# A change to a kernel

A Trainium2 kernel in raw Bass. Each change is traced through the code before it is run; then its result is given, and at the end why.

## The inputs

The reference program's inputs, by name, type and shape:

~~~text
x: float32 [4, 2048, 512]
ctx_1024: float32 [4, 77, 512]
g_xattn: float32 [1]
g_ffn: float32 [1]
L0_ffn_W: float32 [512, 512]
L0_ffn_b: float32 [512]
L0_ffn_lora_down: float32 [4, 100]
L0_ffn_lora_up: float32 [50, 4]
L0_ffn_down_aux: float32 [100, 512]
L0_ffn_up_aux: float32 [512, 50]
~~~

## The kernel

This version passes the check below. Parts that the changes do not touch are left out, as marked.

~~~python
from contextlib import ExitStack
import concourse.bass as bass
from concourse import mybir
F32 = mybir.dt.float32
F32R = mybir.dt.float32r
ALU = mybir.AluOpType
ACT = mybir.ActivationFunctionType
AX = mybir.AxisListType
P = 128
EPS = 1e-5
XRING = 8
UNIT = 2
ORING = 4
TRING = 4
YRING = 3
def build_kernel(nc, x, xt_in, ctx_in, W, b, low_in, low_out, out):
    B, S, D = x.shape
    V = ctx_in.shape[1]
    LR = low_in.shape[1] - D
    U = low_out.shape[0]
    LQ = 32
    KC = D // P
    TB = S // P
    T = B * TB
    HB = XRING
    STATS, ROWS, CENTRE, TURN, PRODUCT, TAKE, SWITCH = HB, HB + 1, HB + 2, HB + 3, HB + 4, HB + 5, 2 * HB - 1
    H = D // 2
    VP = V + 1
    Q = P // 2
    R = VP - Q
    K0 = 96 + R
    DMAS = 5
    FIRST = DMAS + 1
    TAIL = 48
    PACK = (VP, V + TAIL, 2 * V - TAIL)
    BY = 16
    assert TB == 2 * HB and VP + R <= 96 and D == 512 and B == 4 and TAIL % BY == 0 and V <= PACK[2] <= PACK[1] <= P
    x_units = x.rearrange("b (u p n) d -> (b u) p n d", p=P, n=UNIT)
    out_units = out.rearrange("b (u p n) d -> (b u) p n d", p=P, n=UNIT)
    with ExitStack() as stack:
        def sb(name, shape, dt=F32):
            return stack.enter_context(nc.sbuf_tensor(name, shape, dt))
        def ps(name, shape, dt=F32):
            return stack.enter_context(nc.psum_tensor(name, shape, dt))
        def sem(name):
            return stack.enter_context(nc.semaphore(name))
        ident = sb("ident", [P, P])
        b_row = sb("b_row", [P, D])
        tg = sb("tg", [P, 2])
        tg_row = sb("tg_row", [P, 1])
        half_neg = sb("half_neg", [P, 2])
        eps = sb("eps", [P, 2])
        bias_g = sb("bias_g", [P, D])
        low_in_sb = sb("low_in_sb", [low_in.shape[0], LR + D])
        low_out_sb = sb("low_out_sb", [U, LR + D])
        up_st = sb("up_st", [LR, D], F32R)
        dn_st = sb("dn_st", [LR, D], F32R)
        w_all = sb("w_all", [P, 2 + KC * D])
        w_part = w_all[:, 2:2 + KC * D].rearrange("p (c o i) -> p c o i", c=KC, o=KC)
        wc = sb("wc", [P, KC, 2, D + VP], F32R)
        c_rows = sb("c_rows", [P, D])
        c_bn = sb("c_bn", [P, 6])
        c_mv = sb("c_mv", [P, 2])
        c_cent = sb("c_cent", [P, D])
        ct = sb("ct", [P, 2, 2, KC, P], F32R)
        v_hi = sb("v_hi", [P, 2 * D], F32R)
        v_lo = sb("v_lo", [P, 2 * D], F32R)
        stacks = sb("stacks", [P, 2, 2, 2 * D], F32R)
        x_sb = sb("x_sb", [P, XRING, D])
        xt_raw = sb("xt_raw", [P, XRING // UNIT, UNIT, KC, P])
        xT = sb("xT", [P, TRING, 2, KC, P], F32R)
        bn = sb("bn", [P, 2, 6])
        stat = sb("stat", [P, 4, 3])
        stat_eps = sb("stat_eps", [P, 4, 2])
        rs = sb("rs", [P, 4, 2])
        s_max = sb("s_max", [P, 2])
        neg_max = sb("neg_max", [P, 2])
        expd = sb("expd", [P, 2, Q + V - 1])
        e_sum = sb("e_sum", [P, 2])
        e_inv = sb("e_inv", [P, 2])
        p_ext = sb("p_ext", [P, 2, 1 + 2 * V])
        pT = sb("pT", [P, 2, 2, P], F32R)
        x1 = sb("x1", [P, 2, D])
        x1_sum = sb("x1_sum", [P, 2])
        x1_nmean = sb("x1_nmean", [P, 2])
        squares = sb("squares", [P, 2, D])
        x1_bias = sb("x1_bias", [P, 4, D])
        o_sb = sb("o_sb", [P, ORING, D])
        y_ps = ps("y_ps", [P, YRING, 2, D])
        a_ps = ps("a_ps", [P, D])
        c_ps = ps("c_ps", [P, D])
        ct_all = c_ps[:, :].rearrange("p (c v) -> p c v", c=KC)
        def ct_ps(n):
            return ct_all[:, :, 0:PACK[n]]
        def ct_part(n, part):
            return ct[:, n % 2, part, :, 0:PACK[n]]
        def y_half(k, h):
            return y_ps[:, k % YRING, h, :]
        def y_both(k):
            return y_ps[:, k % YRING, :, 0:H]
        def scores(k):
            return y_half(k, 1)[:, H:H + V]
        def p_transposed(k):
            if k >= T - 2:
                return c_ps[:, (k - T + 2) * P:(k - T + 3) * P]
            return y_half(k, 0)[:, H:H + P]
        def twice(k):
            e = expd[:, k % 2, 0:1]
            return bass.AP(tensor=e.tensor, offset=e.offset, ap=[e.ap[0], [Q - 1, 2], [1, V]])
        def cw_ps(n):
            return a_ps[0:VP, :] if n == 0 else c_ps[0:PACK[n], :]
        def up_bank():
            return y_ps[0:LR, 0, 0, :]
        def w_bank(c):
            return y_ps[:, 1 + c // 2, c % 2, :]
        ld_x = [sem(f"ld_x{i}") for i in range(XRING // UNIT)]
        st_o = [sem(f"st_o{i}") for i in range(ORING // UNIT)]
        ld_w = [sem(f"ld_w{i}") for i in range(KC)]
        ld_b, ld_in, ld_out, ld_ctx = (sem(n) for n in ("ld_b", "ld_in", "ld_out", "ld_ctx"))
        zeroed, ident_ok, tg_ok, biasg_ok = (sem(n) for n in ("zeroed", "ident_ok", "tg_ok", "biasg_ok"))
# ... lines 121 to 125 left out
        c_cols, cw_mm, v_hi_ok, v_lo_ok = (sem(n) for n in ("c_cols", "cw_mm", "v_hi_ok", "v_lo_ok"))
        stacked = [sem(f"stacked{i}") for i in range(2)]
        ld_xt = [sem(f"ld_xt{i}") for i in range(XRING // UNIT)]
        xh_ready, xl_ready, x_done = (sem(n) for n in ("xh_ready", "xl_ready", "x_done"))
        bn_ok, mv_ready, rs_own, rs_ready = (sem(n) for n in ("bn_ok", "mv_ready", "rs_own", "rs_ready"))
        max_own, nmax_ready, exp_done, inv_ready, p_ready = (
            sem(n) for n in ("max_own", "nmax_ready", "exp_done", "inv_ready", "p_ready"))
        expd_ok, x0_hi, first_hi, first_lo = (sem(n) for n in ("expd_ok", "x0_hi", "first_hi", "first_lo"))
        s_ready, pt_ready, pT_hi, pT_lo, a_ready, y_ready = (
            sem(n) for n in ("s_ready", "pt_ready", "pT_hi", "pT_lo", "a_ready", "y_ready"))
        last_x1b_ready = sem("last_x1b_ready")
        x1_ready, nmean_ready, var1_ready, x1b_ready, out_ready = (
            sem(n) for n in ("x1_ready", "nmean_ready", "var1_ready", "x1b_ready", "out_ready"))
        def all_tiles(step, prep, until=T + 1):
            for t in range(until):
                step(t, t)
                if t % TB >= HB and t < T - 2 * TB:
                    prep(t // TB + 1, t % TB)
        def switches(t, k):
            return t % TB == k and t < T - TB
        def packs(t, k):
            return t % TB == k and t < T - 2 * TB
        def columns_done(n):
            return 2 * n + 2 + (2 if n >= 2 else 0)
        def real(t):
            return 0 <= t < T
        def first(t, n):
            return t < n
        def x_landed(eng, t, k):
            eng.wait_ge(ld_x[k % XRING // UNIT], 16 * (unit_turn(t, k, XRING) + 1))
        def xt_landed(eng, t, k):
            if t == 0:
                eng.wait_ge(ld_first_xt, 16)
            else:
                eng.wait_ge(ld_xt[k % XRING // UNIT], 16 * (unit_turn(t, k, XRING) + 1))
        def stack_landed(n):
            return 16 * (FIRST, DMAS + 2, FIRST + 3 + DMAS + 1, 2 * DMAS + 2)[n]
        def unit_turn(t, k, ring):
            return t // ring
# ... lines 165 to 169 left out
        def _(sp):
# ... lines 171 to 185 left out
            def stack_hi(n, at, cols):
                lead = 1 if n else 0
                copy(n, slice(lead, VP), 0, v_hi, at, cols)
                copy(n, slice(96, K0), 0, v_hi, at + Q - lead, cols)
                copy(n, slice(lead, Q), 1, v_hi, at, cols)
            def stack_lo(n, at, cols):
                lead = 1 if n else 0
                copy(n, slice(VP, VP + R), 0, v_lo, at + Q - lead, cols)
                copy(n, slice(Q + lead, P), 1, v_lo, at, cols)
# ... lines 195 to 222 left out
            def unit(u):
                o, i, later = u % (ORING // UNIT), u % (XRING // UNIT), u + XRING // UNIT
                sp.wait_ge(out_ready, UNIT * u + UNIT)
                sp.dma_start(out_units[u].rearrange("p n d -> p (n d)"),
                             o_sb[:, UNIT * o:UNIT * o + UNIT, :].rearrange("p n d -> p (n d)")).then_inc(st_o[o], 16)
                if later < T // UNIT:
                    load_x(later, i)
                    sp.wait_ge(xl_ready, UNIT * u + UNIT)
                    load_xt(later, i)
# ... lines 232 to 252 left out
            NU = TB // UNIT
            for u in range(B * NU - 1):
                n, k = u // NU, u % NU
                if n < 2 and k == 1:
                    sp.wait_ge(v_lo_ok, 2 * n + 2)
                    load_ctx(n + 1)
                if n == 0 and k == 0:
# ... lines 260 to 264 left out
                if n == 1 and k == 1:
                    sp.wait_ge(y_ready, TB)
                    stack_head(2)
                if n == 1 and k == NU - 2:
                    rows_cast(2)
                    stack_rest(2)
                if n == 2 and k == 1:
                    sp.wait_ge(y_ready, 2 * TB)
                    stack_hi(3, V - TAIL, slice(0, 2 * D))
                    stack_lo(3, V - TAIL, slice(0, 2 * D))
                unit(u)
            for n in range(UNIT):
                t = T - UNIT + n
                sp.wait_ge(out_ready, t + 1)
                sp.dma_start(out_units[T // UNIT - 1][:, n, :], o_sb[:, t % ORING, :]).then_inc(st_o[-1], 16)
            for i, s in enumerate(st_o):
                sp.wait_ge(s, 16 * (T // ORING) + (16 * (UNIT - 1) if i == len(st_o) - 1 else 0))
        @block.gpsimd
        def _(pool):
            pool.memset(ident[:, :], 0.0).then_inc(ident_ok, 1)
            pool.memset(half_neg[:, :], -0.5).then_inc(ident_ok, 1)
            pool.memset(eps[:, :], EPS).then_inc(ident_ok, 1)
            pool.wait_ge(ident_ok, 3)
            pool.affine_select(out=ident[:, :], in_=ident[:, :], compare_op=ALU.not_equal, fill=1.0,
                               base=0, pattern=[[-1, P]], channel_multiplier=1).then_inc(ident_ok, 1)
            pool.memset(c_rows[0:1, :], 0.0).then_inc(row0_ok, 1)
            pool.memset(stacks[:, :, 0, :].bitcast(F32), 0.0).then_inc(zeroed, 1)
            pool.memset(wc[:, :, :, D + V:D + VP].bitcast(F32), 0.0).then_inc(zeroed, 1)
            def x_lo(t, k):
                if t == 0:
                    pool.wait_ge(x0_hi, 1)
                else:
                    pool.wait_ge(xh_ready, t)
                pool.tensor_tensor(xT[:, k % TRING, 1, :, :], xt_raw[:, k % XRING // UNIT, k % UNIT, :, :],
                                   xT[:, k % TRING, 0, :, :].bitcast(F32), ALU.subtract).then_inc(xl_ready, 1)
            def step(t, k):
                if real(t - 1) and real(t):
                    j, q = (k - 1) % 2, (k - 1) % 4
                    if first(t - 1, 1):
                        pool.wait_ge(biasg_ok, 1)
                    pool.wait_ge(x1_ready, t)
                    if not first(t, 5):
                        pool.wait_ge(out_ready, t - 4)
                    pool.tensor_tensor(x1_bias[:, q, :], x1[:, j, :], bias_g[:, :], ALU.add).then_inc(x1b_ready, 1)
                if not real(t):
                    if real(t + 2):
                        x_lo(t + 2, k + 2)
                q, a, b = (k + 2) % 4, 0 if real(t + 2) else 1, 2 if real(t - 1) else 1
                if real(t - 1):
                    pool.wait_ge(var1_ready, t)
                if real(t + 2):
                    pool.wait_ge(mv_ready, t + 3)
                pool.tensor_tensor(stat_eps[:, q, a:b], stat[:, q, 1 + a:1 + b], eps[:, a:b], ALU.add).then_inc(rs_own, 1)
                pool.wait_ge(rs_own, t + 3)
                pool.tensor_tensor(rs[:, q, a:b], stat_eps[:, q, a:b], half_neg[:, a:b], ALU.pow).then_inc(rs_ready, 1)
                if real(t) and real(t + 2):
                    x_lo(t + 2, k + 2)
            def prep(n, k):
                pass
            xt_landed(pool, 0, 0)
            pool.tensor_copy(xT[:, 0, 0, :, :], xt_raw[:, 0, 0, :, :]).then_inc(x0_hi, 1)
            for k in (-2, -1):
                step(k, k)
            pool.wait_ge(ld_b, 16)
            pool.tensor_scalar(bias_g[:, :], b_row[:, 0:D], tg[:, 1:2], None, ALU.mult).then_inc(biasg_ok, 1)
            all_tiles(step, prep)
        @block.scalar
        def _(act):
            act.dma_start(c_rows[1:VP, :], ctx_in[0]).then_inc(ld_ctx, 16)
            act.dma_start(low_out_sb[:, :], low_out).then_inc(ld_out, 16)
            load_w(act, 1)
            act.dma_start(xt_raw[:, 0, 0, :, :].rearrange("p c r -> p (c r)"), xt_in[0, :, 0:D]).then_inc(ld_first_xt, 16)
            def ctx_rows_hi(n):
                act.wait_ge(ld_ctx, 32 * n + 16)
                if n == 0:
                    act.wait_ge(row0_ok, 1)
                    act.wait_ge(tg_ok, 1)
                else:
                    act.wait_ge(stacked[(n - 1) % 2], stack_landed(n - 1))
                if n == 2:
                    act.wait_ge(stacked[0], 16 * (FIRST + 3))
                act.activation(v_hi[0:PACK[n], 0:D], c_rows[0:PACK[n], :], ACT.Copy, scale=tg[0:PACK[n], 0:1]).then_inc(v_hi_ok, 1)
            def ctx_product_hi(n):
                act.wait_ge(cw_mm, n + 1)
                act.activation(v_hi[0:PACK[n], D:2 * D], cw_ps(n), ACT.Copy, scale=tg[0:PACK[n], 0:1]).then_inc(v_hi_ok, 1)
            def prep(n, k):
                if k == TURN:
                    act.wait_ge(c_tr, n + 1)
                    act.activation(ct_part(n, 0), ct_ps(n), ACT.Copy).then_inc(ct_hi_ok, 1)
            def ctx_columns(n):
                act.wait_ge(s_ready, TB * n)
                act.wait_ge(ct_lo_ok, min(n, 2) + 1)
                for part in range(2):
                    if n == 2:
                        act.activation(wc[:, :, part, D:D + TAIL], ct[:, 1, part, :, V:V + TAIL].bitcast(F32), ACT.Copy)\
                            .then_inc(c_cols, 1)
                        act.activation(wc[:, :, part, D + TAIL:D + V], ct[:, 0, part, :, 0:V - TAIL].bitcast(F32), ACT.Copy)\
                            .then_inc(c_cols, 1)
                    else:
                        at = 0 if n == 1 else V - TAIL
                        act.activation(wc[:, :, part, D:D + V], ct[:, n % 2 if n == 1 else 0, part, :, at:at + V].bitcast(F32),
                                       ACT.Copy).then_inc(c_cols, 1)
            def x_hi(t, k):
                xt_landed(act, t, k)
                if not first(t, TRING):
                    act.wait_ge(x_done, t - TRING + 1)
                act.activation(xT[:, k % TRING, 0, :, :], xt_raw[:, k % XRING // UNIT, k % UNIT, :, :], ACT.Copy)\
                    .then_inc(xh_ready, 1)
            def p_hi(t, k):
                act.wait_ge(pt_ready, t + 1)
                act.activation(pT[0:96, k % 2, 0, :], p_transposed(k)[0:96, :], ACT.Copy).then_inc(pT_hi, 1)
                act.activation(pT[Q:P, k % 2, 1, :], p_transposed(k)[0:Q, :], ACT.Copy).then_inc(pT_hi, 1)
            def exponents(t, k):
                j = k % 2
                act.wait_ge(nmax_ready, t + 1)
                if first(t, 1):
                    act.wait_ge(expd_ok, 1)
                act.activation(expd[:, j, 0:V], scores(k), ACT.Exp, bias=neg_max[:, j:j + 1],
                               scale=rs[:, k % 4, 0:1], accum_out=e_sum[:, j:j + 1]).then_inc(exp_done, 1)
            def probabilities(t, k):
                j = k % 2
                act.wait_ge(inv_ready, t + 1)
                act.activation(p_ext[:, j, 1:1 + 2 * V].rearrange("p (a v) -> p a v", a=2), twice(k), ACT.Copy,
                               scale=e_inv[:, j:j + 1]).then_inc(p_ready, 1)
            def variance(t, k):
                s = (k + 3) % 4
                act.wait_ge(nmean_ready, t + 1)
                act.activation(squares[:, k % 2, :], x1[:, k % 2, :], ACT.Square, bias=x1_nmean[:, k % 2:k % 2 + 1],
                               scale=D ** -0.5, accum_out=stat[:, s, 2:3]).then_inc(var1_ready, 1)
            def first_product_hi():
                act.wait_ge(cw_mm, 1)
                act.wait_ge(zeroed, 1)
                act.wait_ge(row_gate_ok, 1)
                act.activation(stacks[0:VP, 0, 0, D:2 * D], cw_ps(0), ACT.Copy, scale=tg_row[0:VP, 0:1]).then_inc(first_hi, 1)
            def first_product_copies():
                act.wait_ge(first_hi, 1)
                act.activation(stacks[0:Q, 0, 1, D:2 * D], stacks[0:Q, 0, 0, D:2 * D].bitcast(F32), ACT.Copy)\
                    .then_inc(first_hi, 1)
                act.activation(stacks[96:K0, 0, 0, D:2 * D], stacks[Q:VP, 0, 0, D:2 * D].bitcast(F32), ACT.Copy)\
                    .then_inc(first_hi, 1)
            def step(t, k):
                if real(t - 1):
                    p_hi(t - 1, k - 1)
                if t == T:
                    variance(t - 2, k - 2)
                if switches(t, SWITCH):
                    ctx_columns(t // TB + 1)
                if real(t):
                    exponents(t, k)
                if t == 0:
                    first_product_hi()
                if real(t):
                    probabilities(t, k)
                if t == 0:
                    first_product_copies()
                if real(t + 2):
                    x_hi(t + 2, k + 2)
                if real(t - 1) and t != T - 1:
                    variance(t - 1, k - 1)
                if packs(t, STATS):
                    ctx_rows_hi(t // TB + 1)
                if packs(t, TAKE):
                    ctx_product_hi(t // TB + 1)
            act.wait_ge(low_mm, 1)
            act.activation(dn_st[:, :], a_ps[0:LR, :], ACT.Copy).then_inc(dn_hi_ok, 1)
            act.wait_ge(low_mm, 2)
            act.activation(up_st[:, :], up_bank(), ACT.Copy).then_inc(up_hi_ok, 1)
            prep(0, TURN)
            act.wait_ge(ct_hi_ok, 1)
            act.activation(wc[:, :, 0, D:D + V], ct_part(0, 0)[:, :, 1:VP].bitcast(F32), ACT.Copy).then_inc(c_cols, 1)
            act.wait_ge(ld_w[0], 16)
            act.activation(tg[:, :], w_all[:, 0:2], ACT.Tanh).then_inc(tg_ok, 1)
            act.wait_ge(tg_ok, 1)
            act.activation(tg_row[:, :], tg[:, 0:1], ACT.Copy).then_inc(row_gate, 1)
            for c in range(KC):
                act.wait_ge(w_tr, c + 1)
                act.activation(wc[:, c, 0, 0:D], w_bank(c), ACT.Copy, scale=tg[:, 1:2]).then_inc(w_hi_ok, 1)
            ctx_rows_hi(0)
            x_hi(1, 1)
            all_tiles(step, prep)
        @block.tensor
        def _(pe):
            def stay_busy(count):
                for _ in range(count):
                    pe.matmul(y_ps[:, 0, 1, 0:P], ident[:, :], ident[:, :], start=True, stop=True)
# ... lines 450 to 452 left out
            pe.matmul(a_ps[0:LR, :], low_in_sb[:, 0:LR], low_in_sb[:, LR:LR + D], start=True, stop=True)\
                .then_inc(low_mm, 1)
            def prep(n, k):
                if k == TURN:
                    pe.wait_ge(c_centred, n + 1)
                    if n:
                        pe.wait_ge(v_lo_ok, 2 * n)
                    for c in range(KC):
                        mm = pe.transpose(ct_ps(n)[:, c, :], c_cent[0:PACK[n], c * P:(c + 1) * P], ident[0:PACK[n], 0:PACK[n]])
                    mm.then_inc(c_tr, 1)
                if k == PRODUCT:
                    pe.wait_ge(ct_hi_ok, n + 1)
                    pe.wait_ge(ct_lo_ok, n + 1)
                    m = 0
                    for c in range(KC):
                        for lhs, rhs in ((0, 0), (0, 1), (1, 0)):
                            mm = pe.matmul(cw_ps(n), ct_part(n, lhs)[:, c, :], wc[:, c, rhs, 0:D],
                                           start=(m == 0), stop=(m == 3 * KC - 1))
                            m += 1
                    mm.then_inc(cw_mm, 1)
            def x_product(t, k, h, chunks):
                n = H if h == 0 else H + VP
                for c in chunks:
                    for part, w in ((0, 0), (0, 1), (1, 0)):
                        mm = pe.matmul(y_half(k, h)[:, 0:n], xT[:, k % TRING, part, c, :], wc[:, c, w, h * H:h * H + n],
                                       start=(c == 0 and part == 0 and w == 0),
                                       stop=(c == KC - 1 and part == 1), skip_group_check=True)
                if chunks[-1] == KC - 1:
                    mm.then_inc(s_ready if h == 1 else x_done, 1)
            def cw_part(c, lhs, rhs):
                return pe.matmul(cw_ps(0), ct_part(0, lhs)[:, c, :], wc[:, c, rhs, 0:D], start=(c == 0 and lhs == 0 and rhs == 0),
                                 stop=(c == KC - 1 and rhs == 1), skip_group_check=True)
            def first_scores():
                pe.wait_ge(xl_ready, 1)
                pe.wait_ge(c_cols, 2)
                pe.wait_ge(ct_lo_ok, 1)
                for c in range(KC):
# ... lines 490 to 495 left out
                    mm = pe.matmul(y_half(0, 1)[:, 0:H + VP], xT[:, 0, 0, c, :], wc[:, c, 1, H:H + H + VP],
                                   start=False, stop=(c == KC - 1), skip_group_check=True)
                mm.then_inc(s_ready, 1)
                for c in range(KC):
                    mm = cw_part(c, 0, 1)
                mm.then_inc(cw_mm, 1)
            def p_transpose(t, k):
                pe.wait_ge(p_ready, 2 * t + 2)
                pe.matmul(p_transposed(k)[0:96, :], p_ext[:, k % 2, 0:96], ident[:, :],
                          is_transpose=True, start=(t >= T - 2), stop=True, skip_group_check=True).then_inc(pt_ready, 1)
            def p_product(t, k):
                pe.wait_ge(pT_hi, 2 * t + 2)
                pe.wait_ge(pT_lo, 2 * t + 2)
                pair = t // TB % 2
                if k % TB == 0:
                    pe.wait_ge(stacked[pair], stack_landed(t // TB))
                    if t == 0:
                        pe.wait_ge(first_hi, 3)
                        pe.wait_ge(first_lo, 1)
                if not first(t, 1):
                    pe.wait_ge(x1_ready, t)
                rows = (K0, P)
                for s in range(2):
                    mm = pe.matmul(a_ps[:, :], pT[0:rows[s], k % 2, s, :], stacks[0:rows[s], pair, s, 0:D],
                                   start=(s == 0), stop=(s == 1))
                mm.then_inc(a_ready, 1)
                for h in (1, 0):
                    for s in range(2):
                        mm = pe.matmul(y_half(k, h)[:, 0:H], pT[0:rows[s], k % 2, s, :],
                                       stacks[0:rows[s], pair, s, D + h * H:D + (h + 1) * H],
                                       start=False, stop=(s == 1), skip_group_check=True)
                mm.then_inc(y_ready, 1)
            def step(t, k):
                if t == 0:
                    first_scores()
                elif real(t):
                    pe.wait_ge(xl_ready, t + 1)
                    if not first(t, YRING):
                        pe.wait_ge(out_ready, t - YRING + 1)
                    if k % TB == 0:
                        pe.wait_ge(c_cols, columns_done(t // TB))
                    x_product(t, k, 1, range(0, 1))
                if real(t - 1):
                    p_transpose(t - 1, k - 1)
                if real(t):
                    if t:
                        x_product(t, k, 1, range(1, KC))
                    x_product(t, k, 0, range(0, KC // 2))
                if real(t - 1):
                    p_product(t - 1, k - 1)
                if real(t) and t != T - 2:
                    x_product(t, k, 0, range(KC // 2, KC))
            def last_two():
                a, b = T - 2, T - 1
                pe.wait_ge(xl_ready, b + 1)
                pe.wait_ge(out_ready, b - YRING + 1)
                x_product(b, b, 1, range(0, KC // 2))
                p_transpose(a, a)
                x_product(b, b, 1, range(KC // 2, KC))
                x_product(a, a, 0, range(KC // 2, KC))
                p_product(a, a)
                x_product(b, b, 0, range(0, 1))
                p_transpose(b, b)
                x_product(b, b, 0, range(1, KC))
                p_product(b, b)
            def w_transposes(c):
                pe.wait_ge(ld_w[c], 16)
                for o in range(KC):
                    pe.matmul(w_bank(c)[:, o * P:(o + 1) * P], w_part[:, c, o, :], ident[:, :],
                              is_transpose=True, start=(o == 0), stop=False, skip_group_check=True)
            def low_rank(c):
                pe.matmul(w_bank(c), dn_st[:, c * P:(c + 1) * P], up_st[:, :], start=False, stop=True,
                          skip_group_check=True).then_inc(w_tr, 1)
            pe.wait_ge(ld_out, 16)
            pe.matmul(up_bank(), low_out_sb[:, 0:LR], low_out_sb[:, LR:LR + D], start=True, stop=True)\
# ... lines 571 to 576 left out
            for c in range(1, KC):
                w_transposes(c)
                low_rank(c)
            all_tiles(step, prep, T - 1)
            last_two()
        @block.vector
        def _(dve):
            dve.memset(expd[:, :, :], 0.0).then_inc(expd_ok, 1)
            def ctx_rows_lo(n):
                dve.wait_ge(c_own, 2 * n + 1)
                dve.wait_ge(v_hi_ok, 2 * n if n else 1)
                m = PACK[n]
                dve.scalar_tensor_tensor(out=v_lo[0:m, 0:D], in0=c_rows[0:m, :], scalar=tg[0:m, 0:1],
                                         in1=v_hi[0:m, 0:D].bitcast(F32), op0=ALU.mult, op1=ALU.subtract)\
                    .then_inc(v_lo_ok, 1)
            def ctx_mean(n):
                dve.bn_aggr(c_mv[0:PACK[n], :], c_bn[0:PACK[n], :]).then_inc(c_own, 1)
            def prep(n, k):
                if k == STATS:
                    dve.wait_ge(ld_ctx, 32 * n + 16)
                    if n == 0:
                        dve.wait_ge(row0_ok, 1)
                    dve.bn_stats(c_bn[0:PACK[n], :], c_rows[0:PACK[n], :]).then_inc(c_own, 1)
                if k == ROWS:
                    ctx_rows_lo(n)
                    ctx_mean(n)
                if k == CENTRE:
                    dve.wait_ge(c_own, 2 * n + 2)
                    if n == 0:
                        dve.wait_ge(ident_ok, 4)
                        dve.tensor_scalar(c_cent[0:VP, :], c_rows[0:VP, :], c_mv[0:VP, 0:1], ident[0:VP, 0:1],
                                          ALU.subtract, ALU.add).then_inc(c_centred, 1)
                    else:
                        dve.tensor_scalar(c_cent[0:PACK[n], :], c_rows[0:PACK[n], :], c_mv[0:PACK[n], 0:1], None, ALU.subtract)\
                            .then_inc(c_centred, 1)
                if k == TURN:
                    dve.wait_ge(ct_hi_ok, n + 1)
                    dve.tensor_tensor(ct_part(n, 1), ct_ps(n), ct_part(n, 0).bitcast(F32), ALU.subtract)\
                        .then_inc(ct_lo_ok, 1)
                if k == TAKE:
                    dve.wait_ge(v_hi_ok, 2 * n + 1)
                    m = PACK[n]
                    dve.scalar_tensor_tensor(out=v_lo[0:m, D:2 * D], in0=cw_ps(n), scalar=tg[0:m, 0:1],
                                             in1=v_hi[0:m, D:2 * D].bitcast(F32), op0=ALU.mult, op1=ALU.subtract)\
                        .then_inc(v_lo_ok, 1)
            def row_stats(t, k):
                x_landed(dve, t, k)
                dve.bn_stats(bn[:, k % 2, :], x_sb[:, k % XRING, :]).then_inc(bn_ok, 1)
                dve.wait_ge(bn_ok, t + 1)
                dve.bn_aggr(stat[:, k % 4, 0:2], bn[:, k % 2, :]).then_inc(mv_ready, 1)
            def maxima(t, k):
                j = k % 2
                dve.wait_ge(s_ready, t + 1)
                dve.reduce_max(s_max[:, j:j + 1], scores(k), AX.X).then_inc(max_own, 1)
                dve.wait_ge(max_own, t + 1)
                dve.wait_ge(rs_ready, t + 1)
                dve.tensor_scalar(neg_max[:, j:j + 1], s_max[:, j:j + 1], rs[:, k % 4, 0:1], -1.0,
                                  ALU.mult, ALU.mult).then_inc(nmax_ready, 1)
                if not first(t, 2):
                    dve.wait_ge(pt_ready, t - 1)
                dve.tensor_scalar(p_ext[:, j, 0:1], stat[:, k % 4, 0:1], -1.0, None, ALU.mult).then_inc(p_ready, 1)
            def x1_rows(t, k):
                j = k % 2
                dve.wait_ge(a_ready, t + 1)
                if not first(t, 2):
                    dve.wait_ge(var1_ready, t - 1)
                    dve.wait_ge(x1b_ready, t - 1)
                dve.scalar_tensor_tensor(out=x1[:, j, :], in0=a_ps[:, :], scalar=1.0, in1=x_sb[:, k % XRING, :],
                                         op0=ALU.mult, op1=ALU.add, accum_out=x1_sum[:, j:j + 1])\
                    .then_inc(x1_ready, 1)
            def x1_mean(t, k):
                j = k % 2
                dve.wait_ge(x1_ready, t + 1)
                dve.tensor_scalar(x1_nmean[:, j:j + 1], x1_sum[:, j:j + 1], -D ** -1.5, None, ALU.mult)\
                    .then_inc(nmean_ready, 1)
            def inverse(t, k):
                j = k % 2
                dve.wait_ge(exp_done, t + 1)
                dve.reciprocal(e_inv[:, j:j + 1], e_sum[:, j:j + 1]).then_inc(inv_ready, 1)
            def p_lo(t, k):
                j, r = k % 2, p_transposed(k)
                dve.wait_ge(pT_hi, 2 * t + 1)
                dve.tensor_tensor(pT[96:K0, j, 0, :], r[Q:VP, :], pT[Q:VP, j, 0, :].bitcast(F32), ALU.subtract)\
                    .then_inc(pT_lo, 1)
                dve.wait_ge(pT_hi, 2 * t + 2)
                dve.tensor_tensor(pT[0:Q, j, 1, :], r[0:Q, :], pT[0:Q, j, 0, :].bitcast(F32), ALU.subtract)\
                    .then_inc(pT_lo, 1)
            def output(t, k):
                q = k % 4
                dve.wait_ge(y_ready, t + 1)
                dve.wait_ge(rs_ready, t + 4)
                if t == T - 1:
                    dve.wait_ge(last_x1b_ready, 1)
                else:
                    dve.wait_ge(x1b_ready, t + 1)
                if not first(t, ORING):
                    dve.wait_ge(st_o[q // UNIT], 16 * unit_turn(t, k, ORING))
                dve.scalar_tensor_tensor(out=o_sb[:, q, :].rearrange("p (h d) -> p h d", h=2), in0=y_both(k),
                                         scalar=rs[:, (k + 3) % 4, 1:2],
                                         in1=x1_bias[:, q, :].rearrange("p (h d) -> p h d", h=2),
                                         op0=ALU.mult, op1=ALU.add).then_inc(out_ready, 1)
            def first_product_lo():
                dve.wait_ge(first_hi, 1)
                dve.scalar_tensor_tensor(out=v_lo[Q:VP, D:2 * D], in0=cw_ps(0)[Q:VP, :], scalar=tg_row[Q:VP, 0:1],
                                         in1=stacks[Q:VP, 0, 0, D:2 * D].bitcast(F32), op0=ALU.mult, op1=ALU.subtract)\
                    .then_inc(v_lo_ok, 1)
                dve.scalar_tensor_tensor(out=stacks[Q:P, 0, 1, D:2 * D], in0=cw_ps(0)[0:Q, :], scalar=tg_row[0:Q, 0:1],
                                         in1=stacks[0:Q, 0, 0, D:2 * D].bitcast(F32), op0=ALU.mult, op1=ALU.subtract)\
                    .then_inc(first_lo, 1)
            def step(t, k):
                if real(t):
                    maxima(t, k)
                if t == 0:
                    row_stats(1, 1)
                if real(t - 2) and t < T - 1:
                    output(t - 2, k - 2)
                if real(t):
                    inverse(t, k)
                if t == 0:
                    first_product_lo()
                if real(t - 1):
                    x1_rows(t - 1, k - 1)
                    x1_mean(t - 1, k - 1)
                if real(t + 2):
                    row_stats(t + 2, k + 2)
                if not real(t):
                    dve.tensor_tensor(x1_bias[:, (k - 1) % 4, :], x1[:, (k - 1) % 2, :], bias_g[:, :], ALU.add)\
                        .then_inc(last_x1b_ready, 1)
                if real(t):
                    p_lo(t, k)
                if t >= T - 1:
                    output(t - 2, k - 2)
                if t == T:
                    output(t - 1, k - 1)
            prep(0, STATS)
            dve.wait_ge(c_own, 1)
            ctx_mean(0)
# ... lines 714 to 730 left out
                if c == 2:
                    row_stats(0, 0)
            ctx_rows_lo(0)
            all_tiles(step, prep)
def kernel(x, ctx_1024, g_xattn, g_ffn, L0_ffn_W, L0_ffn_b, L0_ffn_lora_down, L0_ffn_lora_up,
           L0_ffn_down_aux, L0_ffn_up_aux):
    import numpy as np
# ... lines 738 to 749 left out
    rows = np.reshape(L0_ffn_W, (d // 128, 128, d // 128, 128))
    rows = np.reshape(np.transpose(rows, (1, 2, 0, 3)), (128, d * d // 128))
# ... lines 752 to 758 left out
    for name, a in ins.items():
        arrays[f"in_{name}"] = np.ascontiguousarray(a)
        args.append(nc.dram_tensor(f"in_{name}", arrays[f"in_{name}"].shape, mybir.dt.from_np(arrays[f"in_{name}"].dtype),
                                   kind="ExternalInput").ap())
    out = nc.dram_tensor("out", x.shape, F32, kind="ExternalOutput").ap()
# ... lines 764 to 767 left out
~~~

## The check

Each version is built for the chip and then run in the instruction-level simulator with its race detector on. The run must end, and the outputs must be finite and agree with the reference within bounds. A version can fail by a data race, a semaphore race, a deadlock, NaN or inf, wrong values, a read of memory that it has not written, or a refusal by the build. The simulator fills memory that was never written with NaN and refuses most reads of bytes that still belong to an earlier tile.

## Change 1, to the kernel above

~~~diff
--- before.py
+++ after.py
@@ -45,47 +45,47 @@
         def sem(name):
             return stack.enter_context(nc.semaphore(name))
         ident = sb("ident", [P, P])
+        wc = sb("wc", [P, KC, 2, D + VP], F32R)
+        xT = sb("xT", [P, TRING, 2, KC, P], F32R)
+        low_in_sb = sb("low_in_sb", [low_in.shape[0], LR + D])
+        low_out_sb = sb("low_out_sb", [U, LR + D])
+        v_hi = sb("v_hi", [P, 2 * D], F32R)
+        v_lo = sb("v_lo", [P, 2 * D], F32R)
+        stacks = sb("stacks", [P, 2, 2, 2 * D], F32R)
+        ct = sb("ct", [P, 2, 2, KC, P], F32R)
+        w_all = sb("w_all", [P, 2 + KC * D])
+        up_st = sb("up_st", [LR, D], F32R)
+        dn_st = sb("dn_st", [LR, D], F32R)
+        c_rows = sb("c_rows", [P, D])
+        c_cent = sb("c_cent", [P, D])
         b_row = sb("b_row", [P, D])
+        pT = sb("pT", [P, 2, 2, P], F32R)
+        p_ext = sb("p_ext", [P, 2, 1 + 2 * V])
         tg = sb("tg", [P, 2])
         tg_row = sb("tg_row", [P, 1])
         half_neg = sb("half_neg", [P, 2])
         eps = sb("eps", [P, 2])
-        bias_g = sb("bias_g", [P, D])
-        low_in_sb = sb("low_in_sb", [low_in.shape[0], LR + D])
-        low_out_sb = sb("low_out_sb", [U, LR + D])
-        up_st = sb("up_st", [LR, D], F32R)
-        dn_st = sb("dn_st", [LR, D], F32R)
-        w_all = sb("w_all", [P, 2 + KC * D])
-        w_part = w_all[:, 2:2 + KC * D].rearrange("p (c o i) -> p c o i", c=KC, o=KC)
-        wc = sb("wc", [P, KC, 2, D + VP], F32R)
-        c_rows = sb("c_rows", [P, D])
         c_bn = sb("c_bn", [P, 6])
         c_mv = sb("c_mv", [P, 2])
-        c_cent = sb("c_cent", [P, D])
-        ct = sb("ct", [P, 2, 2, KC, P], F32R)
-        v_hi = sb("v_hi", [P, 2 * D], F32R)
-        v_lo = sb("v_lo", [P, 2 * D], F32R)
-        stacks = sb("stacks", [P, 2, 2, 2 * D], F32R)
-        x_sb = sb("x_sb", [P, XRING, D])
-        xt_raw = sb("xt_raw", [P, XRING // UNIT, UNIT, KC, P])
-        xT = sb("xT", [P, TRING, 2, KC, P], F32R)
         bn = sb("bn", [P, 2, 6])
         stat = sb("stat", [P, 4, 3])
         stat_eps = sb("stat_eps", [P, 4, 2])
         rs = sb("rs", [P, 4, 2])
         s_max = sb("s_max", [P, 2])
         neg_max = sb("neg_max", [P, 2])
-        expd = sb("expd", [P, 2, Q + V - 1])
         e_sum = sb("e_sum", [P, 2])
         e_inv = sb("e_inv", [P, 2])
-        p_ext = sb("p_ext", [P, 2, 1 + 2 * V])
-        pT = sb("pT", [P, 2, 2, P], F32R)
-        x1 = sb("x1", [P, 2, D])
         x1_sum = sb("x1_sum", [P, 2])
         x1_nmean = sb("x1_nmean", [P, 2])
-        squares = sb("squares", [P, 2, D])
+        expd = sb("expd", [P, 2, Q + V - 1])
+        bias_g = sb("bias_g", [P, D])
+        x1 = sb("x1", [P, 2, D])
         x1_bias = sb("x1_bias", [P, 4, D])
         o_sb = sb("o_sb", [P, ORING, D])
+        squares = sb("squares", [P, 2, D])
+        x_sb = sb("x_sb", [P, XRING, D])
+        xt_raw = sb("xt_raw", [P, XRING // UNIT, UNIT, KC, P])
+        w_part = w_all[:, 2:2 + KC * D].rearrange("p (c o i) -> p c o i", c=KC, o=KC)
         y_ps = ps("y_ps", [P, YRING, 2, D])
         a_ps = ps("a_ps", [P, D])
         c_ps = ps("c_ps", [P, D])
@@ -95,14 +95,22 @@
         def ct_part(n, part):
             return ct[:, n % 2, part, :, 0:PACK[n]]
         def y_half(k, h):
+            if k == T - 1 and h == 1:
+                return c_ps[:, :]
             return y_ps[:, k % YRING, h, :]
+        def spare():
+            return y_ps[:, (T - 1) % YRING, 1, :]
+        def a_bank(k):
+            return spare() if k == T - 1 else a_ps[:, :]
         def y_both(k):
             return y_ps[:, k % YRING, :, 0:H]
         def scores(k):
             return y_half(k, 1)[:, H:H + V]
         def p_transposed(k):
-            if k >= T - 2:
-                return c_ps[:, (k - T + 2) * P:(k - T + 3) * P]
+            if k == T - 1:
+                return c_ps[:, H + VP:H + VP + P]
+            if k == T - 2:
+                return spare()[:, 0:P]
             return y_half(k, 0)[:, H:H + P]
         def twice(k):
             e = expd[:, k % 2, 0:1]
@@ -273,12 +281,14 @@
                     stack_hi(3, V - TAIL, slice(0, 2 * D))
                     stack_lo(3, V - TAIL, slice(0, 2 * D))
                 unit(u)
-            for n in range(UNIT):
-                t = T - UNIT + n
-                sp.wait_ge(out_ready, t + 1)
-                sp.dma_start(out_units[T // UNIT - 1][:, n, :], o_sb[:, t % ORING, :]).then_inc(st_o[-1], 16)
+            sp.wait_ge(out_ready, T - 1)
+            sp.dma_start(out_units[T // UNIT - 1][:, 0, :], o_sb[:, (T - 2) % ORING, :]).then_inc(st_o[-1], 16)
+            for h in range(2):
+                sp.wait_ge(out_ready, T + h)
+                sp.dma_start(out_units[T // UNIT - 1][:, 1, h * H:(h + 1) * H],
+                             o_sb[:, (T - 1) % ORING, h * H:(h + 1) * H]).then_inc(st_o[-1], 16)
             for i, s in enumerate(st_o):
-                sp.wait_ge(s, 16 * (T // ORING) + (16 * (UNIT - 1) if i == len(st_o) - 1 else 0))
+                sp.wait_ge(s, 16 * (T // ORING) + (32 if i == len(st_o) - 1 else 0))
         @block.gpsimd
         def _(pool):
             pool.memset(ident[:, :], 0.0).then_inc(ident_ok, 1)
@@ -298,6 +308,8 @@
                 pool.tensor_tensor(xT[:, k % TRING, 1, :, :], xt_raw[:, k % XRING // UNIT, k % UNIT, :, :],
                                    xT[:, k % TRING, 0, :, :].bitcast(F32), ALU.subtract).then_inc(xl_ready, 1)
             def step(t, k):
+                if t == T - 3:
+                    x_lo(t + 2, k + 2)
                 if real(t - 1) and real(t):
                     j, q = (k - 1) % 2, (k - 1) % 4
                     if first(t - 1, 1):
@@ -317,7 +329,7 @@
                 pool.tensor_tensor(stat_eps[:, q, a:b], stat[:, q, 1 + a:1 + b], eps[:, a:b], ALU.add).then_inc(rs_own, 1)
                 pool.wait_ge(rs_own, t + 3)
                 pool.tensor_tensor(rs[:, q, a:b], stat_eps[:, q, a:b], half_neg[:, a:b], ALU.pow).then_inc(rs_ready, 1)
-                if real(t) and real(t + 2):
+                if real(t) and t < T - 3:
                     x_lo(t + 2, k + 2)
             def prep(n, k):
                 pass
@@ -405,26 +417,35 @@
             def step(t, k):
                 if real(t - 1):
                     p_hi(t - 1, k - 1)
-                if t == T:
-                    variance(t - 2, k - 2)
+                if t == T - 3:
+                    x_hi(t + 2, k + 2)
                 if switches(t, SWITCH):
                     ctx_columns(t // TB + 1)
-                if real(t):
-                    exponents(t, k)
+                exponents(t, k)
                 if t == 0:
                     first_product_hi()
-                if real(t):
-                    probabilities(t, k)
+                probabilities(t, k)
                 if t == 0:
                     first_product_copies()
-                if real(t + 2):
+                if t < T - 3:
                     x_hi(t + 2, k + 2)
-                if real(t - 1) and t != T - 1:
+                if real(t - 1):
                     variance(t - 1, k - 1)
                 if packs(t, STATS):
                     ctx_rows_hi(t // TB + 1)
                 if packs(t, TAKE):
                     ctx_product_hi(t // TB + 1)
+            def last_tiles():
+                p_hi(T - 3, T - 3)
+                exponents(T - 2, T - 2)
+                probabilities(T - 2, T - 2)
+                exponents(T - 1, T - 1)
+                p_hi(T - 2, T - 2)
+                probabilities(T - 1, T - 1)
+                variance(T - 3, T - 3)
+                p_hi(T - 1, T - 1)
+                variance(T - 2, T - 2)
+                variance(T - 1, T - 1)
             act.wait_ge(low_mm, 1)
             act.activation(dn_st[:, :], a_ps[0:LR, :], ACT.Copy).then_inc(dn_hi_ok, 1)
             act.wait_ge(low_mm, 2)
@@ -441,7 +462,8 @@
                 act.activation(wc[:, c, 0, 0:D], w_bank(c), ACT.Copy, scale=tg[:, 1:2]).then_inc(w_hi_ok, 1)
             ctx_rows_hi(0)
             x_hi(1, 1)
-            all_tiles(step, prep)
+            all_tiles(step, prep, T - 2)
+            last_tiles()
         @block.tensor
         def _(pe):
             def stay_busy(count):
@@ -502,8 +524,8 @@
             def p_transpose(t, k):
                 pe.wait_ge(p_ready, 2 * t + 2)
                 pe.matmul(p_transposed(k)[0:96, :], p_ext[:, k % 2, 0:96], ident[:, :],
-                          is_transpose=True, start=(t >= T - 2), stop=True, skip_group_check=True).then_inc(pt_ready, 1)
-            def p_product(t, k):
+                          is_transpose=True, start=(t == T - 2), stop=True, skip_group_check=True).then_inc(pt_ready, 1)
+            def p_rows(t, k):
                 pe.wait_ge(pT_hi, 2 * t + 2)
                 pe.wait_ge(pT_lo, 2 * t + 2)
                 pair = t // TB % 2
@@ -512,13 +534,16 @@
                     if t == 0:
                         pe.wait_ge(first_hi, 3)
                         pe.wait_ge(first_lo, 1)
-                if not first(t, 1):
+                if not first(t, 1) and t < T - 1:
                     pe.wait_ge(x1_ready, t)
                 rows = (K0, P)
                 for s in range(2):
-                    mm = pe.matmul(a_ps[:, :], pT[0:rows[s], k % 2, s, :], stacks[0:rows[s], pair, s, 0:D],
+                    mm = pe.matmul(a_bank(k), pT[0:rows[s], k % 2, s, :], stacks[0:rows[s], pair, s, 0:D],
                                    start=(s == 0), stop=(s == 1))
                 mm.then_inc(a_ready, 1)
+            def p_products(t, k):
+                pair = t // TB % 2
+                rows = (K0, P)
                 for h in (1, 0):
                     for s in range(2):
                         mm = pe.matmul(y_half(k, h)[:, 0:H], pT[0:rows[s], k % 2, s, :],
@@ -528,7 +553,7 @@
             def step(t, k):
                 if t == 0:
                     first_scores()
-                elif real(t):
+                else:
                     pe.wait_ge(xl_ready, t + 1)
                     if not first(t, YRING):
                         pe.wait_ge(out_ready, t - YRING + 1)
@@ -537,27 +562,37 @@
                     x_product(t, k, 1, range(0, 1))
                 if real(t - 1):
                     p_transpose(t - 1, k - 1)
-                if real(t):
-                    if t:
-                        x_product(t, k, 1, range(1, KC))
-                    x_product(t, k, 0, range(0, KC // 2))
+                if t:
+                    x_product(t, k, 1, range(1, KC))
+                x_product(t, k, 0, range(0, KC // 2))
                 if real(t - 1):
-                    p_product(t - 1, k - 1)
-                if real(t) and t != T - 2:
-                    x_product(t, k, 0, range(KC // 2, KC))
-            def last_two():
-                a, b = T - 2, T - 1
+                    p_rows(t - 1, k - 1)
+                    p_products(t - 1, k - 1)
+                x_product(t, k, 0, range(KC // 2, KC))
+            def last_three():
+                z, a, b = T - 3, T - 2, T - 1
+                pe.wait_ge(xl_ready, a + 1)
+                pe.wait_ge(out_ready, a - YRING + 1)
+                x_product(a, a, 1, range(0, 1))
+                p_transpose(z, z)
+                x_product(a, a, 1, range(1, KC))
                 pe.wait_ge(xl_ready, b + 1)
+                pe.wait_ge(v_hi_ok, 5)
+                pe.wait_ge(v_lo_ok, 6)
+                x_product(b, b, 1, range(0, KC))
+                p_rows(z, z)
                 pe.wait_ge(out_ready, b - YRING + 1)
-                x_product(b, b, 1, range(0, KC // 2))
                 p_transpose(a, a)
-                x_product(b, b, 1, range(KC // 2, KC))
-                x_product(a, a, 0, range(KC // 2, KC))
-                p_product(a, a)
+                p_products(z, z)
+                x_product(a, a, 0, range(0, KC - 1))
+                p_rows(a, a)
+                p_transpose(b, b)
+                x_product(a, a, 0, range(KC - 1, KC))
+                p_products(a, a)
                 x_product(b, b, 0, range(0, 1))
-                p_transpose(b, b)
+                p_rows(b, b)
                 x_product(b, b, 0, range(1, KC))
-                p_product(b, b)
+                p_products(b, b)
             def w_transposes(c):
                 pe.wait_ge(ld_w[c], 16)
                 for o in range(KC):
@@ -577,8 +612,8 @@
             for c in range(1, KC):
                 w_transposes(c)
                 low_rank(c)
-            all_tiles(step, prep, T - 1)
-            last_two()
+            all_tiles(step, prep, T - 2)
+            last_three()
         @block.vector
         def _(dve):
             dve.memset(expd[:, :, :], 0.0).then_inc(expd_ok, 1)
@@ -641,7 +676,7 @@
                 if not first(t, 2):
                     dve.wait_ge(var1_ready, t - 1)
                     dve.wait_ge(x1b_ready, t - 1)
-                dve.scalar_tensor_tensor(out=x1[:, j, :], in0=a_ps[:, :], scalar=1.0, in1=x_sb[:, k % XRING, :],
+                dve.scalar_tensor_tensor(out=x1[:, j, :], in0=a_bank(k), scalar=1.0, in1=x_sb[:, k % XRING, :],
                                          op0=ALU.mult, op1=ALU.add, accum_out=x1_sum[:, j:j + 1])\
                     .then_inc(x1_ready, 1)
             def x1_mean(t, k):
@@ -671,10 +706,16 @@
                     dve.wait_ge(x1b_ready, t + 1)
                 if not first(t, ORING):
                     dve.wait_ge(st_o[q // UNIT], 16 * unit_turn(t, k, ORING))
-                dve.scalar_tensor_tensor(out=o_sb[:, q, :].rearrange("p (h d) -> p h d", h=2), in0=y_both(k),
-                                         scalar=rs[:, (k + 3) % 4, 1:2],
-                                         in1=x1_bias[:, q, :].rearrange("p (h d) -> p h d", h=2),
-                                         op0=ALU.mult, op1=ALU.add).then_inc(out_ready, 1)
+                if t == T - 1:
+                    for h in range(2):
+                        cols = slice(h * H, (h + 1) * H)
+                        dve.scalar_tensor_tensor(out=o_sb[:, q, cols], in0=y_half(k, h)[:, 0:H], scalar=rs[:, (k + 3) % 4, 1:2],
+                                                 in1=x1_bias[:, q, cols], op0=ALU.mult, op1=ALU.add).then_inc(out_ready, 1)
+                else:
+                    dve.scalar_tensor_tensor(out=o_sb[:, q, :].rearrange("p (h d) -> p h d", h=2), in0=y_both(k),
+                                             scalar=rs[:, (k + 3) % 4, 1:2],
+                                             in1=x1_bias[:, q, :].rearrange("p (h d) -> p h d", h=2),
+                                             op0=ALU.mult, op1=ALU.add).then_inc(out_ready, 1)
             def first_product_lo():
                 dve.wait_ge(first_hi, 1)
                 dve.scalar_tensor_tensor(out=v_lo[Q:VP, D:2 * D], in0=cw_ps(0)[Q:VP, :], scalar=tg_row[Q:VP, 0:1],
@@ -684,30 +725,41 @@
                                          in1=stacks[0:Q, 0, 0, D:2 * D].bitcast(F32), op0=ALU.mult, op1=ALU.subtract)\
                     .then_inc(first_lo, 1)
             def step(t, k):
-                if real(t):
-                    maxima(t, k)
+                maxima(t, k)
                 if t == 0:
                     row_stats(1, 1)
-                if real(t - 2) and t < T - 1:
+                if real(t - 2):
                     output(t - 2, k - 2)
-                if real(t):
-                    inverse(t, k)
+                inverse(t, k)
                 if t == 0:
                     first_product_lo()
                 if real(t - 1):
                     x1_rows(t - 1, k - 1)
                     x1_mean(t - 1, k - 1)
-                if real(t + 2):
-                    row_stats(t + 2, k + 2)
-                if not real(t):
-                    dve.tensor_tensor(x1_bias[:, (k - 1) % 4, :], x1[:, (k - 1) % 2, :], bias_g[:, :], ALU.add)\
-                        .then_inc(last_x1b_ready, 1)
-                if real(t):
-                    p_lo(t, k)
-                if t >= T - 1:
-                    output(t - 2, k - 2)
-                if t == T:
-                    output(t - 1, k - 1)
+                row_stats(t + 2, k + 2)
+                p_lo(t, k)
+            def last_x1_bias():
+                dve.wait_ge(biasg_ok, 1)
+                dve.tensor_tensor(x1_bias[:, (T - 1) % 4, :], x1[:, (T - 1) % 2, :], bias_g[:, :], ALU.add).then_inc(last_x1b_ready, 1)
+            def last_tiles():
+                maxima(T - 2, T - 2)
+                output(T - 4, T - 4)
+                inverse(T - 2, T - 2)
+                maxima(T - 1, T - 1)
+                x1_rows(T - 3, T - 3)
+                inverse(T - 1, T - 1)
+                x1_mean(T - 3, T - 3)
+                p_lo(T - 2, T - 2)
+                x1_rows(T - 2, T - 2)
+                p_lo(T - 1, T - 1)
+                x1_mean(T - 2, T - 2)
+                output(T - 3, T - 3)
+                x1_rows(T - 1, T - 1)
+                x1_mean(T - 1, T - 1)
+                output(T - 2, T - 2)
+                dve.wait_ge(x1_ready, T)
+                last_x1_bias()
+                output(T - 1, T - 1)
             prep(0, STATS)
             dve.wait_ge(c_own, 1)
             ctx_mean(0)
@@ -731,7 +783,8 @@
                 if c == 2:
                     row_stats(0, 0)
             ctx_rows_lo(0)
-            all_tiles(step, prep)
+            all_tiles(step, prep, T - 2)
+            last_tiles()
 def kernel(x, ctx_1024, g_xattn, g_ffn, L0_ffn_W, L0_ffn_b, L0_ffn_lora_down, L0_ffn_lora_up,
            L0_ffn_down_aux, L0_ffn_up_aux):
     import numpy as np
~~~

### Trace

1. Hunks in order, with TB=16 and T=64.
   - SBUF declarations reordered: same names and shapes; `w_part` now follows `w_all`.
   - PSUM: `y_half(63,1)` becomes `c_ps`; `spare()` is `y_ps[:,0,1,:]` (63%3=0); `a_bank(63)` is that bank; `p_transposed(63)` is `c_ps[:, H+VP:H+VP+P]`; `p_transposed(62)` is `spare()[:,0:128]`.
   - SP: the last tile is stored in two halves; `out_ready` now ends at 65, and the final `st_o[-1]` wait adds 32.
   - Pool: `x_lo(63)` moves to the front of step 61.
   - ACT: steps run to t=61, then `last_tiles`; `x_hi(63)` moves earlier.
   - PE: `p_product` is split into `p_rows` and `p_products`; `last_three` replaces `last_two`.
   - DVE: steps run to t=61, then `last_tiles`; `output(63)` is split in two; `last_x1_bias` is added.

2. Declarations. Sizes do not change, so the space total stays put. Each name is declared before use, and `w_part` comes after `w_all`. This closes.

3. Is `c_ps` free when PE starts tile 63's scores there? The last earlier readers are the n=2 product takes. `v_hi_ok` gets 1 for n=0, then two each for n=1 and n=2, reaching 5. `v_lo_ok` gets two per n, reaching 6. `pe.wait_ge(v_hi_ok, 5)` and `pe.wait_ge(v_lo_ok, 6)` therefore cover both readers.

4. Does `p_transpose(63)` with `start=False` land cleanly? The assert `VP + R <= 96` with R=VP-64 gives VP<=80, so the slice ends at 256+80+128=464 or less, inside the 512 columns. `x_product(b,b,1)` starts with `start=True`, which by the Trainium skill's PSUM page clears the written bits of the whole bank, and it writes only columns below H+VP. The transposed columns are still clear, so the fp32 transpose overwrites them, and the partial sums in columns 0..255 keep their bits for `p_products(b,b)`.

5. Is `spare()` free for `p_transpose(62)`? It was `y_half(60,1)`. `pe.wait_ge(out_ready, b - YRING + 1)` waits for 61, which is `output(60)`. Later `p_rows(63)` overwrites it as `a_bank(63)`, after `pT_hi`>=128 and `pT_lo`>=128; those include ACT's and DVE's reads of tile 62's transpose. The skipped `x1_ready` wait for t=63 guarded `a_ps`, which is no longer the target. No loss there.

6. Store counts. `st_o[1]` receives 15 whole units plus three pieces: 18·16=288. The wait is 16·16+32=288. `out_ready` goes 63, 64, 65, and SP waits 63, 64, 65 with the matching o_sb columns. Both agree.

7. Pool and ACT early moves. `x_lo(63)` waits `xh_ready`>=63, and one further count comes from tile 0's separate copy; `x_hi(63)` is issued in ACT step 61 and waits `x_done`>=60, tile 59's product of the earlier slot holder. Pool then issues the step-61 statistics for tile 63, giving `rs_ready`=64. Tile 62's `x_lo` falls in step 60 through `t < T - 3`. Each tile is produced once.

8. Is there a cycle at the tail?
   - `p_rows(62)` needs `pT_lo`>=126 (DVE `p_lo(62)`, issued before `x1_rows(62)`) and `x1_ready`>=62 (`x1_rows(61)`, earlier still).
   - `p_transpose(63)` follows `p_rows(62)`; ACT's `p_hi(63)` comes after `variance(61)`, whose mean DVE has already issued.
   - `x1_rows(63)` needs `var1_ready`>=62 (that `variance(61)`) and `x1b_ready`>=62 from Pool step 62.
   - `output(61)` needs `rs_ready`>=65, from Pool step 62 after `var1_ready`>=62.
   Every wait points at something issued earlier in its own queue, or not blocked by it.

9. `p_ready` has two producers: DVE's `tensor_scalar(p_ext[:, j, 0:1], ...).then_inc(p_ready, 1)` in `maxima(t)` and ACT's `...scale=e_inv...).then_inc(p_ready, 1)` in `probabilities(t)`. PE waits `pe.wait_ge(p_ready, 2 * t + 2)`. That sum means "both producers of tile t" only if neither can run one tile ahead. What kept DVE back before? In `step(t)`, `maxima(t+1)` came after `p_lo(t)`, which waits `pT_hi`>=2t+1. That count comes from `p_hi(t)`, which needs `pt_ready`>=t+1, so `p_transpose(t)` had already happened. Also `last_two` raised the `s_ready` count for 63 only after `p_transpose(a, a)`.

10. Now the same wait at t=62, value 126. The new DVE order is `maxima(62)`, `output(60)`, `inverse(62)`, `maxima(63)`, ..., `p_lo(62)`. So `maxima(63)` no longer follows `p_lo(62)`. PE issues the whole `x_product(b, b, 1, range(0, KC))`, hence `s_ready`=64, before `p_transpose(a, a)`. Can DVE's 64th increment come before ACT's 63rd?
   - `maxima(63)` waits `s_ready`>=64, its own `max_own`, `rs_ready`>=64 (Pool step 61, which needs only `var1_ready`>=61), and `pt_ready`>=62 (`p_transpose(61)`). None depends on `probabilities(62)`.
   - `probabilities(62)` waits only `inv_ready`>=63, from `inverse(62)`. ACT may still be executing it while DVE goes on to `maxima(63)`.
   - With DVE at 64 and ACT at 62 (tiles 0..61), `p_ready` = 126.

11. Do the PE waits between restore the order? `p_rows(z, z)` waits `pT_hi`>=124 and `pT_lo`>=124, both from tile 61, and `x1_ready`>=61. The `out_ready`>=61 wait is `output(60)`, placed before `inverse(62)` on DVE. None follows `probabilities(62)`. So the wait for 126 can be met by either ACT's tile-62 increment or DVE's tile-63 increment. In the second case, `p_transpose(62)` reads `p_ext[:, 0, 0:96]` while ACT is still writing columns 1 onward of that slot. The architecture page states that engines run in parallel and synchronise only through semaphores, so no order comes from elsewhere.

12. Remaining places. `p_transpose(61)` waits 124; `maxima(62)` stands after DVE's `p_lo(61)`, so that wait is sound. `p_transpose(63)` waits for the final total of 128, which leaves no choice. `pT_hi`, `pT_lo`, `pt_ready` and `x1b_ready` each have one producing engine. The `last_x1_bias` operands are covered by `dve.wait_ge(x1_ready, T)` and `biasg_ok`. Parts of load and first-stage code are left out, but they run long before this tail and the finding does not rest on them.

13. Weighing. Bank reuse, counts and queue order close. The fault is the `p_ready` wait at 126, which two different sets of increments can satisfy; the accompanying unordered access to `p_ext` slot 0 is its consequence. A typical run may well finish `probabilities(62)` first and give right numbers, but the ordering is missing on paper whatever the timing. The forecast is that the race detector reports a semaphore race on `p_ready`, with a data race on `p_ext` as the second candidate.

Verdict before the run: it fails with a semaphore race (chance of passing: 14 in 100).

### Result

The version failed with a semaphore race.

~~~text
SemaphoreRace: PE (I-4187) waits for semaphore $156 p_ready >= 126, which can be met by Activation (I-1736) (incremented it to 126) and also by DVE (I-6031) (incremented it to 127): on hardware the wait may pass after either.
~~~

## Trying a fix

Steps 10 and 11 found it: PE's `p_ready` >= 126 is `p_transpose(62)`; Activation's 126 is `probabilities(62)`, DVE's 127 is `maxima(63)`, moved ahead of `p_lo(62)`. Each producer needs its own count; a separate semaphore supplies it and keeps the new order.

~~~diff
--- before.py
+++ after.py
@@ -143,4 +143,5 @@
             sem(n) for n in ("s_ready", "pt_ready", "pT_hi", "pT_lo", "a_ready", "y_ready"))
         last_x1b_ready = sem("last_x1b_ready")
+        p_col_ready = sem("p_col_ready")
         x1_ready, nmean_ready, var1_ready, x1b_ready, out_ready = (
             sem(n) for n in ("x1_ready", "nmean_ready", "var1_ready", "x1b_ready", "out_ready"))
@@ -523,5 +524,6 @@
                 mm.then_inc(cw_mm, 1)
             def p_transpose(t, k):
-                pe.wait_ge(p_ready, 2 * t + 2)
+                pe.wait_ge(p_ready, t + 1)
+                pe.wait_ge(p_col_ready, t + 1)
                 pe.matmul(p_transposed(k)[0:96, :], p_ext[:, k % 2, 0:96], ident[:, :],
                           is_transpose=True, start=(t == T - 2), stop=True, skip_group_check=True).then_inc(pt_ready, 1)
@@ -670,5 +672,5 @@
                 if not first(t, 2):
                     dve.wait_ge(pt_ready, t - 1)
-                dve.tensor_scalar(p_ext[:, j, 0:1], stat[:, k % 4, 0:1], -1.0, None, ALU.mult).then_inc(p_ready, 1)
+                dve.tensor_scalar(p_ext[:, j, 0:1], stat[:, k % 4, 0:1], -1.0, None, ALU.mult).then_inc(p_col_ready, 1)
             def x1_rows(t, k):
                 j = k % 2
~~~

ACT and DVE each raise their own semaphore once per tile, so `t + 1` on both means both writes of tile t whatever runs ahead. The tail's bank reuse and other waits recount cleanly, and no wait is added to ACT or DVE. The risks are a left-out use of `p_ready`, which is unlikely, the count of semaphores, and a second race in the reordered tail that the first one hid. Chance of passing: 85 in 100.

The patched version passed the check.

The pass confirms that two counts, each with one producer, remove the ambiguity, and no second race shows behind it. The patch cures the fault and gives up no overlap: DVE keeps its new order, at the price of one more semaphore and one more PE wait per tile. That no left-out line uses `p_ready` was a guess. Separate counts are not the only cure: the shared count would also be sound if DVE's increment for tile 63 were ordered after `probabilities(62)` or after PE's wait. The patched version was not run on a chip.

## Why change 1 failed

The deciding rule, from the message and the code, is that a count must identify its increments; where every increment is 1, as here, an increment that the wait does not count must be ordered after the wait or after the increments that it counts. In change 1, DVE's increment in `maxima(63)` is ordered after neither. Before the change, `p_lo(62)` ahead of `maxima(63)` on DVE kept that true. A chip can be harmed: by the architecture page engines synchronise only through semaphores, so PE could read slot 0 of `p_ext` during ACT's write.

The trace in hindsight. The forecast was right, and by the true cause: steps 9 to 11 decided it. The message shows the other order of arrival from step 10's count.

Step 7 is false in "one further count comes from tile 0's separate copy": that copy increments `x0_hi`; `xh_ready` gets 63 from `x_hi(1)` to `x_hi(63)`. Step 10 is false in "needs only `var1_ready`>=61": Pool step 61 also waits `mv_ready`>=64, and before that `xh_ready`>=63, `x1_ready`>=61 and `out_ready`>=57. None of these follows `probabilities(62)`, so the finding stands.

The `p_ext` data race of step 13 goes with the same repair. The patched version's pass also settles the bank reuse and the tail's order for the simulator.

To carry over. When work is moved ahead, recheck each semaphore that more than one engine increments and one wait sums: see whether one producer can now make a later increment, not ordered after the wait, while another still owes one that the wait counts.
